# Sine attention followed by a top-two routed mixture of expert layers

A Trainium2 kernel in raw Bass, and a series of changes to it. Each change is traced through the code, then its result is given.

Eight rows of 512 tokens pass through a slot schedule of 32 slots per row, and each engine walks the same slot numbers in its own queue. In every even slot the PE forms two units of attention scores in PSUM, ACT applies the sine to one unit per slot, and once per two units the PE sums values into `o_ps`; projections, transposes and routing of neighbouring rows share `r_ps`. The vector engine does the residuals, norms and dispatch arithmetic, Pool scatters and gathers token rows by expert, and the sync engine moves tiles. Expert jobs run as `gate_up`, `silu`, `hidden` and `down`, partly between the score units and partly in a tail after them. Only counted semaphores order the engines, so each reuse of a PSUM bank or ring buffer depends on a wait for its earlier reader.

## The inputs

The reference program's inputs, by name, type and shape:

~~~text
L0_attn_x: float32 [8, 512, 128]
L0_attn_Wq: float32 [128, 128]
L0_attn_bq: float32 [128]
L0_attn_Wk: float32 [128, 128]
L0_attn_bk: float32 [128]
L0_attn_Wv: float32 [128, 128]
L0_attn_bv: float32 [128]
L0_attn_Wo: float32 [128, 128]
L0_attn_bo: float32 [128]
L0_ffn_Wg_s: float32 [256, 128]
L0_ffn_Wu_s: float32 [256, 128]
L0_ffn_Wd_s: float32 [128, 256]
L0_ffn_Wg: float32 [8, 256, 128]
L0_ffn_Wu: float32 [8, 256, 128]
L0_ffn_Wd: float32 [8, 128, 256]
L0_ffn_Wr: float32 [8, 128]
L0_ffn_rb: float32 [8]
~~~

## The kernel

This version passes the check below. Parts that the changes do not touch are left out, as marked.

~~~python
from contextlib import ExitStack
import numpy as np
import concourse.bass as bass
from concourse import mybir
ALU = mybir.AluOpType
ACT = mybir.ActivationFunctionType
AX = mybir.AxisListType
F32 = mybir.dt.float32
F16 = mybir.dt.float16
U32 = mybir.dt.uint32
I32 = mybir.dt.int32
P = 128
ROWS, SEQ, DM = 8, 512, 128
HEADS, DK = 16, 8
GROUPS, PER = 4, 4
TT = SEQ // P
EXP, HID, CH = 9, 256, 2
ROUTED = EXP - 1
PAD = ROUTED + 6
EPS = 1e-5
GRID = 128.0
MAGIC_K, MAGIC_Q = 1.5 * 2.0 ** 15, 2.0 ** 15
KSCALE = 8.0
QSCALE = (GRID / KSCALE) * 30.0 / (np.sqrt(DK) * 2.0 * np.pi)
SIN_SCALE = -float(np.nextafter(np.float32(2.0 * np.pi / GRID), np.float32(0.0)))
PAIRS = HEADS // 2
SUM_ROW, BACK_ROW = 24, 25
def two_halves(hi, lo):
    bits = np.array([lo, hi], np.float16).view(np.float32)
    return float(bits[0])
TWO_MAGIC_Q = two_halves(MAGIC_Q, MAGIC_Q)
TWO_MAGIC_K = two_halves(MAGIC_K, MAGIC_K)
TWO_BACK_K = -two_halves(-MAGIC_K, -MAGIC_K)
XSCALE, WSCALE = 256.0, 64.0
HSCALE = 16.0
UNSCALE = 1.0 / (XSCALE * WSCALE)
DOWN_UNSCALE = 1.0 / (HSCALE * WSCALE)
WCOLS = 2 * HID + CH * DM
PIECES = WCOLS // P
GU_PIECES, D_PIECES = range(2 * CH), range(2 * CH, PIECES)
TO_WHOLE = 1.5 * 2.0 ** 23
SLOTS = 2 * GROUPS * TT
UNITS = SLOTS // 2
RING = 4
LAG = 4
LAST_SUMS = {0: 14, 2: 15}
TAIL = ROWS * SLOTS
TAIL_SUMS = {0: 14, 1: 15}
S_XT1, S_COPYX1, S_Q, S_SCALEQ, S_K, S_SCALEK, S_V = 1, 2, 3, 4, 8, 9, 11
S_QHI, S_QLO, S_KHI, S_KLO, S_PLACEV, S_KNEG = 5, 6, 10, 12, 13, 13
S_STOREQ, S_LOADQ, S_STOREK, S_LOADK = 7, 12, 14, 20
S_STATS1, S_AGGR1, S_POW1, S_APPLY1, S_ADDBO = 27, 28, 28, 29, 31
S_COPYO, S_OUT, S_RES, S_STATS2, S_AGGR2, S_POW2, S_APPLY2, S_XHI, S_XLO = 3, 6, 7, 8, 9, 9, 11, 14, 15
S_XT2, S_COPYX2, S_ROUTE, S_LOGIT, S_TANH, S_TOP, S_CHOOSE = 16, 17, 19, 20, 20, 21, 22
S_PREFIX, S_DISPATCH, S_SCATTER = 23, 24, 27
E_COPYO, E_OUT, E_RES, E_POW2, E_APPLY2, E_XHI, E_XLO = 1, 4, 5, 6, 8, 11, 13
E_XT2, E_COPYX2, E_ROUTE, E_LOGIT, E_TANH, E_TOP, E_CHOOSE = 16, 17, 20, 21, 21, 23, 25
E_TILES = 26
PLACE_AT = {1: 2, 3: 3, 9: 4, 11: 5, 17: 6, 19: 7}
FIRST_SHIFT = 2
DVE_COPIES = (0, 1, 2)
PREP_FIRST, PREP_EVERY = 12, 4
ROUTE_GROUPS = [(0, 1), (2, 3), (4, 5), (6,)]
DENSE = 7
GROUP_OF = {j: g for g, rows in enumerate(ROUTE_GROUPS) for j in rows}
GTILES = [2 * TT * len(rows) + ROUTED - 1 for rows in ROUTE_GROUPS]
MAXT = max(GTILES)
MAXN = TT * max(len(rows) for rows in ROUTE_GROUPS)
XT, GR, HR, HB, YR = 3, 2, 2, 4, 4
BATCH = 23
SETS = 3
def token_tile(g, j, t):
    return MAXN - TT * len(ROUTE_GROUPS[g]) + TT * ROUTE_GROUPS[g].index(j) + t
def scatter_slot(g, k):
    return SLOTS * (ROUTE_GROUPS[g][-1] + 1) + S_SCATTER + k + k // 2
SCATTERS = [2 * TT * len(rows) for rows in ROUTE_GROUPS]
SHARED, SPARSE, FULL = "shared", "sparse", "full"
# ... lines 78 to 111 left out
JOBS, GU_SLOT = plan()
NJ = len(JOBS)
GU_MAIN = sum(a < TAIL for a in GU_SLOT)
def down_slots():
    out = []
    for d, a in enumerate(GU_SLOT):
        if d < GU_MAIN and a + 6 >= TAIL:
            a = TAIL if a + 6 <= TAIL + 1 else out[-1] + 2
        else:
            a = a + (8 if d >= GU_MAIN else 6)
        out.append(max(a, out[-1]) if out else a)
    return out
D_SLOT = down_slots()
def down_homes():
    out = ["up"] * (GU_MAIN - 1) + ["gate"]
    for a in D_SLOT[GU_MAIN:]:
        out.append("r" if a >= TAIL + E_CHOOSE + 4 and out[-1] == "o" else "o")
    return out
D_HOME = down_homes()
def score_sets():
    busy = [(0, max(PLACE_AT) + 3)] + [(g - 3, d + 3) for g, d in zip(GU_SLOT[:GU_MAIN], D_SLOT)] + [(GU_SLOT[GU_MAIN - 1], TAIL)]
    last, out = {0: -1, 1: -3, 2: -2}, []
    for a in range(TAIL):
        free = [0, 1, 2] if not any(lo <= a <= hi for lo, hi in busy) else [1, 2]
        mine = min(free, key=lambda i: last[i])
        out.append((mine, last[mine] if last[mine] >= 0 else None))
        last[mine] = a
    return out
SCORE_SET = score_sets()
def tile_before(a):
    return max((d for d in range(GU_MAIN) if D_SLOT[d] < a), default=None)
def third_before(a):
    return max((i for i in range(a + 1) if SCORE_SET[i][0] == 0), default=None)
ROUTED_JOBS = [d for d, job in enumerate(JOBS) if job[0] == SPARSE]
RANK = {d: r for r, d in enumerate(ROUTED_JOBS)}
LAST_JOB = {}
for _d, _job in enumerate(JOBS):
    LAST_JOB[_job[:2]] = _d
END = D_SLOT[-1] + 1
def batches():
    return [(g, a, min(a + BATCH, GTILES[g])) for g in range(len(ROUTE_GROUPS)) for a in range(0, GTILES[g], BATCH)]
BATCHES = batches()
LOADS = [(g, k, min(2, GTILES[g] - k)) for g in range(len(ROUTE_GROUPS)) for k in range(0, GTILES[g], 2)]
def load_of(d):
    _, g, t, _, _ = JOBS[d]
    return LOADS.index((g, t - t % 2, min(2, GTILES[g] - t + t % 2)))
LAST_OF_LOAD = {load_of(d): d for d in ROUTED_JOBS}
# ... lines 159 to 166 left out
ROW_SLOT = row_slots()
Y_SLOT = [D_SLOT[d] + 1 for d in ROUTED_JOBS]
LAST_RANK = [RANK[LAST_JOB[SPARSE, g]] for g in range(len(ROUTE_GROUPS))]
# ... lines 170 to 182 left out
GATHER_SLOT = gather_slots()
GATHERS_BEFORE = [sum(SCATTERS[:g]) for g in range(len(ROUTE_GROUPS))]
# ... lines 185 to 189 left out
END = max(END, combine_slot(len(ROUTE_GROUPS) - 1, 0) + TT + 3)
HI_ACT = [d for d in range(NJ) if d >= GU_MAIN]
_gathering = {a for slots in GATHER_SLOT for a in slots}
LO_DVE = [d for d in HI_ACT if GU_SLOT[d] + 2 in _gathering or GATHER_SLOT[-1][-1] <= GU_SLOT[d] <= GATHER_SLOT[-1][-1] + 3]
HI_DVE = [d for d in range(NJ) if d not in HI_ACT]
LO_POOL = [d for d in range(NJ) if d not in LO_DVE]
Y_ACT = [d for d in ROUTED_JOBS if D_SLOT[d] >= TAIL]
READ_DVE = [d for d in range(NJ) if d not in Y_ACT]
# ... lines 198 to 202 left out
GU_AT, D_AT = at(GU_SLOT), at(D_SLOT)
ROWS_AT, Y_AT = at(ROW_SLOT), at(Y_SLOT)
def first_use(g, first):
    return next(a for a, job in zip(GU_SLOT, JOBS) if job[:2] == (SPARSE, g) and job[2] + job[4] > first)
BATCH_AT = at([first_use(g, first) - 2 for g, first, _ in BATCHES])
TURNED = 6
for _j in range(ROWS - TURNED):
    assert GU_SLOT[LAST_JOB[SHARED, _j]] < SLOTS * (_j + TURNED + 1) + S_XT2
def scatters_at(a):
    return [(g, k // (2 * TT), k // 2 % TT, k % 2) for g in range(len(ROUTE_GROUPS))
            for k in range(SCATTERS[g]) if scatter_slot(g, k) == a]
def gathers_at(a):
    return [(g, k // (2 * TT), k // 2 % TT, k % 2) for g in range(len(ROUTE_GROUPS))
            for k, slot in enumerate(GATHER_SLOT[g]) if slot == a]
def combines_at(a):
    return [(g, row) for g, rows in enumerate(ROUTE_GROUPS) for row in range(len(rows)) if combine_slot(g, row) == a]
def combined_rows(g, row):
    return sum(len(rows) for rows in ROUTE_GROUPS[:g]) + row + 1
def prep_at(a):
    e, off = divmod(a - PREP_FIRST, PREP_EVERY)
    return e if 0 <= e < EXP and off == 0 else None
def sine_attention_moe_kernel(nc, x, wq, bq, wk, bk, wv, bv, wo, bo, wgu, wd, wr, rb, ident, out):
    with ExitStack() as ctx:
        def sb(name, shape, dt=F32):
            return ctx.enter_context(nc.sbuf_tensor(name, shape, dt))
        def ps(name, shape):
            return ctx.enter_context(nc.psum_tensor(name, shape, F32))
        def sem(name):
            return ctx.enter_context(nc.semaphore(name))
        def sems(name, n):
            return [sem(f"{name}{i}") for i in range(n)]
        def dram(name, shape, dt):
            return nc.dram_tensor(name, shape, dt, kind="Internal").ap()
        score = [ps(f"score{i}", [P, 2, SEQ]) for i in range(2)]
        tile_ps = ps("tile_ps", [P, 2, SEQ])
        o_ps, r_ps = (ps(n, [P, SEQ]) for n in ("o_ps", "r_ps"))
        sets = [tile_ps, score[0], score[1]]
        tail_sets = [tile_ps] + [sets[SCORE_SET[TAIL - 2 + i][0]] for i in range(2)]
        g_ps, d_ps = tile_ps[:, 0, :], tile_ps[:, 1, :]
        x_all = sb("x_all", [P, ROWS * TT * DM])
        keys = [sb(f"keys{i}", [P, PAIRS, SEQ], F16) for i in range(2)]
        queries = [sb(f"queries{i}", [P, PAIRS, SEQ], F16) for i in range(2)]
        magic, magic_sum, magic_back, two_back = (sb(n, [P, 1]) for n in ("magic", "magic_sum", "magic_back", "two_back"))
        vals = [sb(f"vals{i}", [P, TT, HEADS * 32]) for i in range(2)]
        attn = [sb(f"attn{i}", [P, PER, SEQ]) for i in range(RING)]
        wq_s, wk_s, wv_s, wo_s, id_s = (sb(n, [P, DM]) for n in ("wq_s", "wk_s", "wv_s", "wo_s", "id_s"))
        id16, upper, ones = (sb(n, [P, P], F16) for n in ("id16", "upper", "ones"))
# ... lines 250 to 328 left out
        def x_row(b):
            return x_all[:, b * TT * DM:(b + 1) * TT * DM]
        def x_tile(b, t):
            return x_all[:, (b * TT + t) * DM:(b * TT + t + 1) * DM]
        block = ctx.enter_context(nc.Block())
        def in_chunks(half):
            return half.rearrange("p (c n) -> p c n", c=CH)
        def gu_banks(d):
            if d < GU_MAIN:
                return in_chunks(g_ps[:, 0:HID]), in_chunks(g_ps[:, HID:2 * HID])
            mine = tail_sets[(d - GU_MAIN + 1) % SETS]
            n = JOBS[d][4]
            return tuple(in_chunks(mine[:, k, 0:n * HID]) for k in range(2))
        def first_ring(size):
            return (GU_MAIN % (2 * size) + 1) // 2
        def buffer_of(size, d):
            if d < GU_MAIN:
                return d % (2 * size) // 2
            return (d - GU_MAIN + first_ring(size)) % size
        def cells(ring, d):
# ... lines 349 to 356 left out
        def d_bank(d):
            home = {"up": d_ps, "gate": g_ps, "o": o_ps[:, :], "r": r_ps[:, :]}[D_HOME[d]]
            return home[:, 0:JOBS[d][4] * DM]
        def own(e):
            return ROUTED if e == 0 else e - 1
        def wait_hi(engine, d):
            if d in HI_ACT:
                engine.wait_ge(hi_by_act, HI_ACT.index(d) + 1)
            else:
                engine.wait_ge(hi_by_dve, HI_DVE.index(d) + 1)
        def wait_lo(engine, d):
            if d in LO_DVE:
                engine.wait_ge(lo_by_dve, LO_DVE.index(d) + 1)
            else:
                engine.wait_ge(lo_by_pool, LO_POOL.index(d) + 1)
        def wait_read(engine, d):
            if d in Y_ACT:
                engine.wait_ge(y_copied, Y_ACT.index(d) + 1)
            else:
                engine.wait_ge(d_read, READ_DVE.index(d) + 1)
        def back_rows(g, row):
            return 2 * MAXN if g == len(ROUTE_GROUPS) - 1 else row * 2 * TT
        def gathers_of(g, row):
            return gathered[2 if g == len(ROUTE_GROUPS) - 1 else row]
        def scattered_by(g):
            return 16 * (GATHERS_BEFORE[g] + SCATTERS[g])
        @block.sync
        def _(sync):
            x_tiles = x.rearrange("b (t p) d -> p b t d", p=P)
            out_rows = out.rearrange("b (t p) d -> p b t d", p=P)
            def load_x(b, loaded):
                sync.dma_start(x_row(b).rearrange("p (t d) -> p t d", t=TT), x_tiles[:, b]).then_inc(loaded, 16)
# ... lines 389 to 395 left out
            def store_q(n):
                sync.wait_ge(q_split, n + 1)
                hi, lo = (q_parts[:, i:i + 1, :] for i in range(2))
                sync.dma_start(q_four[:, 0:2], hi.broadcast_to([P, 2, SEQ])).then_inc(q_stored, 16)
                sync.dma_start(q_four[:, 2:4], lo.broadcast_to([P, 2, SEQ])).then_inc(q_stored, 16)
                sync.dma_start(q_three[:, 0:2], hi.broadcast_to([P, 2, SEQ])).then_inc(q_stored, 16)
                sync.dma_start(q_three[:, 2:3], lo).then_inc(q_stored, 16)
            def load_heads(tile, three, four, pairs, loaded):
                for i in range(2):
# ... lines 405 to 413 left out
            def load_keys(n):
                sync.wait_ge(k_stored, 64 * n)
                load_heads(keys[n % 2], k_three, k_four, slice(0, PAIRS), k_loaded)
            def stage_weights(e):
                if e >= 2:
                    sync.wait_ge(w_split, e - 1)
                mine = stage[e % 2]
                sync.dma_start(mine[:, 0:2 * HID], wgu[e]).then_inc(staged[e % 2], 16)
                sync.dma_start(mine[:, 2 * HID:].rearrange("p (c n) -> p c n", c=CH),
                               wd[e].rearrange("(c p) n -> p c n", p=P)).then_inc(staged[e % 2], 16)
            def load_rows(n):
                g, tile, count = LOADS[n]
                sync.wait_ge(scattered, scattered_by(g))
                if n >= XT:
                    sync.wait_ge(gu_done, LAST_OF_LOAD[n - XT] + 1)
                sync.dma_start_transpose(xt[n % XT][:, :, 0:count * P],
                                         x_sorted[g % 2][tile * P:(tile + count) * P, :]).then_inc(xt_loaded[n % XT], 16)
            def clear(i):
                sync.wait_ge(zeroed, 1)
# ... lines 433 to 443 left out
            def store_row(j, count):
                sync.wait_ge(combined, count)
                sync.dma_start(out_rows[:, j], x_row(j).rearrange("p (t d) -> p t d", t=TT)).then_inc(out_stored, 16)
            def store_last(t):
                wait_read(sync, JOBS.index((FULL, DENSE, t, ROUTED - 1, 2)))
                sync.dma_start(out_rows[:, DENSE, t:t + 2], x_all[:, (DENSE * TT + t) * DM:(DENSE * TT + t + 2) * DM].rearrange("p (t d) -> p t d", t=2)).then_inc(out_stored, 16)
            load_x(0, ld_x0)
# ... lines 451 to 493 left out
        def _(pe):
            def xt1(n):
                pe.wait_ge(xn_ready, 2 * n + 2)
                if n == 1 or n == 2:
                    pe.wait_ge(v_ready, n)
                    pe.wait_ge(q_placed, 1)
                if n >= 3:
                    pe.wait_ge(logit_ready, n - 2)
                    pe.wait_ge(pos_ready, sum(rows[-1] <= n - 3 for rows in ROUTE_GROUPS))
                for t in range(TT):
                    mm = pe.transpose(r_ps[:, t * P:(t + 1) * P], xn[:, t, :], id_s[:, :])
                mm.then_inc(xt1_done, 1)
            def project_q(n, bank):
                pe.wait_ge(xt_ready, n + 1)
                pe.matmul(bank, wq_s[:, :], xn_t[:, :], start=True, stop=True).then_inc(q_done, 1)
# ... lines 509 to 512 left out
                    pe.wait_ge(x1_done, n - 1)
                pe.matmul(bank, wk_s[:, :], xn_t[:, :], start=True, stop=True).then_inc(k_done, 1)
            def project_v(n, bank):
                if n:
                    pe.wait_ge(kf_ready, n + 1)
                for t in range(TT):
                    mm = pe.matmul(bank[:, t * P:(t + 1) * P], xn_t[:, t * P:(t + 1) * P], wv_s[:, :],
                                   start=True, stop=True)
                mm.then_inc(v_done, 1)
            def wait_tile_read(a):
                d = tile_before(a)
                if d is None:
                    pe.wait_ge(q_placed, max(PLACE_AT.values()) + 1)
                    pe.wait_ge(k_placed, max(PLACE_AT.values()) + 1)
                else:
                    pe.wait_ge(hid_ready, d + 1)
                    wait_read(pe, d)
            def scores(b, u):
                j, kt, h = u // 2 // TT, u // 2 % TT, u % 2
                if b == 0 and kt == 0:
                    pe.wait_ge(q_placed, 2 * j + h + 1)
                    pe.wait_ge(k_placed, 2 * j + h + 1)
                if b and u == 0:
                    pe.wait_ge(q_loaded, b * 64)
                    pe.wait_ge(k_loaded, b * 64)
                which, user = SCORE_SET[b * SLOTS + u]
                if which == 0:
                    wait_tile_read(b * SLOTS + u)
                if user is not None:
                    pe.wait_ge(sined, user + 1)
                elif u == 1:
                    pe.wait_ge(v_ready, 1)
                for i in range(2):
                    rows = slice(64 * i, 64 * i + 64)
                    mm = pe.matmul(sets[which][:, i, :], keys[b % 2][rows, 2 * j + h, kt * P:(kt + 1) * P],
                                   queries[b % 2][rows, 2 * j + h, :], start=True, stop=True)
                mm.then_inc(scored, 1)
            def sum_values(b, k):
                j, kt = k // TT, k % TT
                pe.wait_ge(sined, b * SLOTS + 2 * k + 2)
                if k == 0:
                    pe.wait_ge(v_ready, b + 1)
                    if b:
                        pe.wait_ge(o_ready, b)
                for i in range(PER):
                    h = (j * PER + i) * 32
                    mm = pe.matmul(o_ps[32 * i:32 * i + 32, :], vals[b % 2][:, kt, h:h + 32], attn[k % RING][:, i, :],
                                   start=(k == 0), stop=(k == UNITS - 1))
                mm.then_inc(summed, 1)
            def project_out(j):
                pe.wait_ge(o_ready, j + 1)
                if j + 2 < ROWS:
                    pe.wait_ge(qf_ready, j + 3)
                else:
                    pe.wait_ge(logit_ready, j)
                    pe.wait_ge(pos_ready, sum(rows[-1] <= j - 1 for rows in ROUTE_GROUPS))
                for t in range(TT):
                    mm = pe.matmul(r_ps[:, t * P:(t + 1) * P], o_t[:, t * P:(t + 1) * P], wo_s[:, :],
                                   start=True, stop=True)
                mm.then_inc(y_done, 1)
            def xt2(j):
                pe.wait_ge(pack_ready, j + 1)
# ... lines 575 to 579 left out
                for half in range(2):
                    for t in range(TT):
                        mm = pe.transpose(turned_rows[:, half * SEQ + t * P:half * SEQ + (t + 1) * P],
                                          x_pack[j % 4][:, t, half * DM:(half + 1) * DM], id16[:, :])
                mm.then_inc(xt2_done, 1)
            def route(j):
                pe.wait_ge(x2t_ready, j + 1)
                x_t = x2_t[j % TURNED]
                for t in range(TT):
# ... lines 589 to 593 left out
                    mm = pe.matmul(here, lo, wr_lo[:, :], start=False, stop=True)
                mm.then_inc(r_done, 1)
            def ranks(g):
                last = ROUTE_GROUPS[g][-1]
                t0 = token_tile(g, ROUTE_GROUPS[g][0], 0)
                picked = mask[g % 2]
                pe.wait_ge(mask_ready, last + 1)
                pe.wait_ge(logit_ready, last + 1)
                pe.matmul(r_ps[:, t0 * ROUTED:(MAXN + 1) * ROUTED], upper[:, :],
                          picked[:, t0:MAXN + 1, :].rearrange("p t e -> p (t e)"), start=True, stop=False, skip_group_check=True)
                for t in range(t0, MAXN):
                    later = MAXN - t
                    mm = pe.matmul(r_ps[:, (t + 1) * ROUTED:(MAXN + 1) * ROUTED].rearrange("p (t e) -> p t e", e=ROUTED), ones[:, :],
                                   picked[:, t:t + 1, :].broadcast_to([P, later, ROUTED]),
                                   start=False, stop=(later == 1), skip_group_check=True)
                mm.then_inc(ranked, 1)
            place_of = {}
            def look_up(g, first, end):
# ... lines 612 to 632 left out
            def gate_up(d):
                kind, row, t, e, n = JOBS[d]
                if kind == SPARSE:
                    load = load_of(d)
                    first = t % 2 * P
                    pe.wait_ge(xt_loaded[load % XT], 16 * (load // XT + 1))
                    halves = [xt[load % XT][:, half, first:first + n * P] for half in range(2)]
                else:
                    pe.wait_ge(x2t_ready, row + 1)
                    halves = [x2_t[row % TURNED][:, half * SEQ + t * P:half * SEQ + (t + n) * P] for half in range(2)]
                pe.wait_ge(w_split, 1 if kind == SHARED else EXP)
                if d >= GU_MAIN + SETS:
                    pe.wait_ge(hid_ready, d - SETS + 1)
                elif d == GU_MAIN:
                    pe.wait_ge(sined, TAIL - 1)
                elif d == GU_MAIN + 1:
                    pe.wait_ge(sined, TAIL)
                elif d:
                    pe.wait_ge(hid_ready, min(d, GU_MAIN))
                if d < GU_MAIN and third_before(GU_SLOT[d]) is not None:
                    pe.wait_ge(sined, third_before(GU_SLOT[d]) + 1)
                if d == GU_MAIN + SETS - 1:
                    wait_read(pe, GU_MAIN - 2)
                    wait_read(pe, GU_MAIN - 1)
                alone = d < GU_MAIN
                look_ahead(d, GU_PIECES if alone else range(0, CH))
                banks = gu_banks(d)
                for k in GU_PIECES:
                    if k == CH and alone:
                        look_ahead(d + 1, GU_PIECES if d + 1 < GU_MAIN else range(0, CH))
# ... lines 663 to 665 left out
                    for m, span in spans:
# ... lines 667 to 671 left out
                        mm = pe.matmul(here, lo_part, hi, start=False, stop=True)
                mm.then_inc(gu_done, 1)
            def down(d):
                kind, row, t, e, n = JOBS[d]
                if D_HOME[d] == "gate":
                    pe.wait_ge(hid_ready, GU_MAIN)
                elif D_HOME[d] == "o":
                    pe.wait_ge(o_ready, ROWS)
# ... lines 680 to 682 left out
                if D_HOME[d] in D_HOME[:d]:
                    wait_read(pe, d - 1 - D_HOME[:d][::-1].index(D_HOME[d]))
                look_ahead(d, D_PIECES)
                his, los = cells(hid_hi, d), cells(hid_lo, d)
                for m in range(n):
                    here = d_bank(d)[:, m * DM:(m + 1) * DM]
                    for c in range(CH):
# ... lines 690 to 695 left out
                        mm = pe.matmul(here, hi, lo_part, start=False, stop=(c == CH - 1))
                mm.then_inc(down_done, 1)
            def put_heads(bank, hi_place, lo_place, pair, halves):
                pe.matmul(bank, hi_place[:, pair, :], halves[:, 0, :], start=True, stop=False)
                pe.matmul(bank, lo_place[:, pair, :], halves[:, 1, :], start=False, stop=True).then_inc(put_done, 1)
            def put_keys(pair, bank):
                put_heads(bank, put_k_hi, put_k_lo, pair, first_k)
            def put_queries(pair, bank):
                put_heads(bank, put_q_hi, put_q_lo, pair, first_q)
# ... lines 705 to 720 left out
            for a in range(END + 1):
# ... lines 722 to 736 left out
                if a in PLACE_AT:
                    pair = PLACE_AT[a]
                    pe.wait_ge(k_placed, pair)
                    put_keys(pair, g_ps)
                    pe.wait_ge(q_placed, pair)
                    put_queries(pair, d_ps)
                if tail == E_OUT:
# ... lines 744 to 773 left out
        def _(act):
# ... lines 775 to 785 left out
                act.wait_ge(k_done, n + 1)
                if n:
                    act.wait_ge(k_split, n)
                act.activation(kf[:, :], bank, ACT.Identity, bias=bks[:, 0:1], scale=KSCALE).then_inc(kf_ready, 1)
            def sine(b, u):
                k = u // 2
                act.wait_ge(scored, b * SLOTS + u + 1)
                if b or k >= RING:
                    act.wait_ge(summed, b * UNITS + k - RING + 1)
                act.activation(attn[k % RING][:, 2 * (u % 2):2 * (u % 2) + 2, :], sets[SCORE_SET[b * SLOTS + u][0]][:, :, :], ACT.Sin,
                               scale=SIN_SCALE).then_inc(sined, 1)
            def copy_o(j):
                act.wait_ge(summed, j * UNITS + UNITS)
                if j:
                    act.wait_ge(y_done, j)
                act.activation(o_t[:, :], o_ps[:, :], ACT.Copy).then_inc(o_ready, 1)
            def copy_x2(j):
                act.wait_ge(xt2_done, j + 1)
                act.activation(x2_t[j % TURNED][:, :], r_ps[:, :].bitcast(F16), ACT.Copy).then_inc(x2t_ready, 1)
# ... lines 805 to 807 left out
            def silu(d):
                act.wait_ge(gu_done, d + 1)
                if d >= GR:
                    act.wait_ge(hid_ready, d - GR + 1)
                act.activation(in_chunks(gate[d % GR][:, 0:JOBS[d][4] * HID]), gu_banks(d)[0], ACT.Silu, scale=UNSCALE).then_inc(gate_ready, 1)
            def hidden_hi(d):
                act.wait_ge(hid_ready, d + 1)
                act.wait_ge(down_done, last_in_cells(HB, d) + 1)
                act.activation(cells(hid_hi, d), cells(hid, d), ACT.Copy).then_inc(hi_by_act, 1)
# ... lines 817 to 835 left out
            for pair, bank in enumerate((r_ps[:, :], score[1][:, 1, :])):
                act.wait_ge(put_done, 3 + pair)
                act.activation(queries[0][:, pair, :], bank, ACT.Identity, bias=q_rest[:, 0:1], scale=1.0).then_inc(q_placed, 1)
            for a in range(END + 1):
                b, s = divmod(a, SLOTS)
# ... lines 841 to 873 left out
        def _(dve):
            def norm_stats(n, which):
                for t in range(TT):
                    ins = dve.bn_stats(stats[which][:, t, :], x_tile(n, t))
                ins.then_inc(stats_done[which], 1)
            def copy_xt(n):
                dve.wait_ge(xt1_done, n + 1)
# ... lines 881 to 892 left out
            def copy_o(j):
                dve.wait_ge(summed, j * UNITS + UNITS)
                if j:
                    dve.wait_ge(y_done, j)
                dve.tensor_copy(o_t[:, :], o_ps[:, :]).then_inc(o_ready, 1)
            def copy_x2(j):
                dve.wait_ge(xt2_done, j + 1)
                dve.tensor_copy(x2_t[j % TURNED][:, :], r_ps[:, :].bitcast(F16)).then_inc(x2t_ready, 1)
            def norm_aggr(n, which):
                dve.wait_ge(stats_done[which], n + 1)
                for t in range(TT):
                    ins = dve.bn_aggr(mv[which][:, t, :], stats[which][:, t, :])
                ins.then_inc(mv_done[which], 1)
                dve.wait_ge(mv_done[which], n + 1)
                if which == 0:
                    dve.tensor_scalar(var_eps[0][:, :], mv[0][:, :, 1], EPS, None, ALU.add).then_inc(var_ready[0], 1)
# ... lines 909 to 917 left out
            def norm_second(n, tiles):
                dve.wait_ge(rstd_ready[1], n + 1)
                for t in tiles:
                    ins = dve.tensor_scalar(xs[:, t, :], x_tile(n, t), mv[1][:, t, 0:1], rstd[1][:, t:t + 1], ALU.subtract, ALU.mult)
                ins.then_inc(xs_ready, 1)
# ... lines 923 to 959 left out
            def place_keys(pair, bank):
                dve.wait_ge(put_done, 1 + pair if pair < 2 else 2 * pair + 1)
                dve.tensor_scalar(keys[0][:, pair, :], bank, k_rest[:, 0:1], None, ALU.add).then_inc(k_placed, 1)
            def place_queries(pair, bank):
                dve.wait_ge(put_done, 2 * pair + 2)
                dve.tensor_scalar(queries[0][:, pair, :], bank, q_rest[:, 0:1], None, ALU.add).then_inc(q_placed, 1)
            def magic_queries(par):
                dve.memset(queries[par][:, :, :].rearrange("p h t -> p (h t)").bitcast(F32), TWO_MAGIC_Q).then_inc(magic_rows, 1)
# ... lines 968 to 976 left out
            def residual(j):
                dve.wait_ge(y_done, j + 1)
                dve.wait_ge(res_ready, j + 1)
                dve.tensor_tensor(x_row(j), r_ps[:, :], x_row(j), ALU.add).then_inc(x1_done, 1)
                dve.wait_ge(x1_done, j + 1)
            def pack_hi(j):
                dve.wait_ge(xs_ready, 2 * j + 2)
                if j == 0:
                    dve.wait_ge(consts, 3)
                if j >= 4:
                    dve.wait_ge(scattered, scattered_by(GROUP_OF[j - 4]))
                    dve.wait_ge(xt2_done, j - 3)
                dve.tensor_copy(x_pack[j % 4][:, :, 0:DM], xs[:, :, :]).then_inc(x_hi_ready, 1)
            def pack_lo(j):
                dve.wait_ge(x_hi_ready, j + 1)
                mine = x_pack[j % 4]
                dve.tensor_tensor(mine[:, :, DM:2 * DM], xs[:, :, :], mine[:, :, 0:DM], ALU.subtract).then_inc(pack_ready, 1)
            def logits(j):
                dve.wait_ge(r_done, j + 1)
                bias = rb_s[:, :].unsqueeze(1).broadcast_to([P, TT, ROUTED])
                dve.scalar_tensor_tensor(out=logit[:, :, :], in0=r_ps[:, 0:TT * ROUTED].rearrange("p (t e) -> p t e", t=TT),
                                         scalar=UNSCALE, in1=bias, op0=ALU.mult, op1=ALU.add).then_inc(logit_ready, 1)
            def top_two(j):
                step = 4 * j
                dve.wait_ge(tanh_ready, j + 1)
                dve.tensor_scalar(prob[:, :, 0:ROUTED], tanh_z[:, :, :], 0.5 * DOWN_UNSCALE, 0.5 * DOWN_UNSCALE, ALU.mult, ALU.add).then_inc(top_step, 1)
                dve.wait_ge(top_step, step + 1)
                for t in range(TT):
                    ins = dve.max(top8[:, t, :], prob[:, t, 0:ROUTED])
                ins.then_inc(top_step, 1)
                dve.wait_ge(top_step, step + 2)
                dve.tensor_copy(wanted[:, :, 0:2], top8[:, :, 0:2]).then_inc(top_step, 1)
            def choose(j):
                g = GROUP_OF.get(j, len(ROUTE_GROUPS))
                t0 = token_tile(g, j, 0) if j in GROUP_OF else 0
                step = 4 * j
                dve.wait_ge(top_step, step + 3)
                for t in range(TT):
                    ins = dve.match_replace(rest[:, t, :], wanted[:, t, :], prob[:, t, :], -2.0)
                ins.then_inc(top_step, 1)
                dve.wait_ge(top_step, step + 4)
                if j in GROUP_OF:
                    dve.tensor_scalar(mask[g % 2][:, t0:t0 + TT, :], rest[:, :, 0:ROUTED], -1.5, None, ALU.is_lt).then_inc(mask_ready, 1)
                dve.scalar_tensor_tensor(out=weight[g % 2][:, t0:t0 + TT, :], in0=rest[:, :, 0:ROUTED], scalar=-1.5,
                                         in1=prob[:, :, 0:ROUTED], op0=ALU.is_lt, op1=ALU.mult).then_inc(weight_ready, 1)
            def settle(g, k):
                dve.wait_ge(place_step, 13 * g + k)
# ... lines 1024 to 1041 left out
            def places(g):
                tiles = slice(token_tile(g, ROUTE_GROUPS[g][0], 0), MAXN)
                dve.wait_ge(pos_ready, g + 1)
                dve.scalar_tensor_tensor(out=chosen[:, tiles, :], in0=pos[:, tiles, :], scalar=1.0, in1=mask[g % 2][:, tiles, :],
                                         op0=ALU.add, op1=ALU.mult).then_inc(place_step, 1)
                settle(g, 8)
                dve.tensor_reduce(far[:, tiles], chosen[:, tiles, :], AX.X, ALU.max)
                dve.tensor_reduce(both[:, tiles], chosen[:, tiles, :], AX.X, ALU.add).then_inc(place_step, 1)
                settle(g, 9)
                dve.scalar_tensor_tensor(out=place[g][0][:, tiles], in0=both[:, tiles], scalar=-1.0, in1=far[:, tiles],
                                         op0=ALU.add, op1=ALU.subtract)
                dve.tensor_scalar(place[g][1][:, tiles], far[:, tiles], -1.0, None, ALU.add).then_inc(places_ready, 1)
            def tile_experts(g):
                nt = GTILES[g]
                ends = scan[3][0:1, ROUTED:].unsqueeze(1).broadcast_to([1, nt, ROUTED])
                dve.tensor_tensor(started[0:1, 0:nt, :], ends, tile_no[0:1, 0:nt].unsqueeze(2).broadcast_to([1, nt, ROUTED]), ALU.is_le).then_inc(place_step, 1)
                settle(g, 10)
                dve.tensor_reduce(passed[0:1, 0:nt], started[0:1, 0:nt, :], AX.X, ALU.add).then_inc(place_step, 1)
                settle(g, 11)
                dve.tensor_scalar(expert[g][0:1, 0:nt], passed[0:1, 0:nt], float(ROUTED - 1), float(P), ALU.min, ALU.mult).then_inc(experts_ready, 1)
            def shares(g):
                t0 = token_tile(g, ROUTE_GROUPS[g][0], 0)
                tiles, n = slice(t0, MAXN), MAXN - t0
                w = weight[g % 2][:, tiles, :]
                dve.tensor_tensor(is_far[:, tiles, :], chosen[:, tiles, :], far[:, tiles].unsqueeze(2).broadcast_to([P, n, ROUTED]), ALU.is_equal).then_inc(place_step, 1)
                settle(g, 12)
                dve.tensor_tensor(far_w[:, tiles, :], is_far[:, tiles, :], w, ALU.mult).then_inc(place_step, 1)
                settle(g, 13)
                dve.tensor_tensor(near_w[:, tiles, :], w, far_w[:, tiles, :], ALU.subtract).then_inc(shares_ready, 1)
                dve.tensor_reduce(share[g][1][:, tiles], far_w[:, tiles, :], AX.X, ALU.add)
                dve.wait_ge(shares_ready, 2 * g + 1)
                dve.tensor_reduce(share[g][0][:, tiles], near_w[:, tiles, :], AX.X, ALU.add).then_inc(shares_ready, 1)
            def hidden(d):
                dve.wait_ge(gate_ready, d + 1)
                before_it = last_in_cells(HR, d)
                if before_it is not None:
                    wait_lo(dve, before_it)
                dve.scalar_tensor_tensor(out=cells(hid, d), in0=gu_banks(d)[1], scalar=UNSCALE * HSCALE, in1=in_chunks(gate[d % GR][:, 0:JOBS[d][4] * HID]),
                                         op0=ALU.mult, op1=ALU.mult).then_inc(hid_ready, 1)
                if d in HI_ACT:
                    return
                dve.wait_ge(hid_ready, d + 1)
                before_it = last_in_cells(HB, d)
                if before_it is not None:
                    dve.wait_ge(down_done, before_it + 1)
                dve.tensor_copy(cells(hid_hi, d), cells(hid, d)).then_inc(hi_by_dve, 1)
            def hidden_lo(d):
                wait_hi(dve, d)
                dve.tensor_tensor(cells(hid_lo, d), cells(hid, d), cells(hid_hi, d), ALU.subtract).then_inc(lo_by_dve, 1)
            def read_down(d):
# ... lines 1092 to 1101 left out
                if kind == SHARED:
                    dve.wait_ge(x1_done, row + 1)
                    dve.scalar_tensor_tensor(out=mine, in0=here, scalar=DOWN_UNSCALE, in1=mine, op0=ALU.mult, op1=ALU.add).then_inc(d_read, 1)
                    return
                dve.wait_ge(weight_ready, ROWS)
                wait_read(dve, JOBS.index((FULL, row, t, e - 1, 2) if e else (SHARED, row, t, None, 2)))
                for m in range(2):
                    ins = dve.scalar_tensor_tensor(out=x_tile(row, t + m), in0=here[:, m * DM:(m + 1) * DM], scalar=weight[len(ROUTE_GROUPS) % 2][:, t + m, e:e + 1],
# ... lines 1110 to 1164 left out
            for a in range(END + 1):
                b, s = divmod(a, SLOTS)
                tail = a - TAIL
                ahead = s - FIRST_SHIFT if b == 0 else s
                for i in D_AT.get(a, ()):
                    if i in READ_DVE:
                        read_down(i)
                for i in GU_AT.get(a - 3, ()):
                    if i in LO_DVE:
                        hidden_lo(i)
                if 1 <= b < ROWS:
                    if s == S_RES:
                        residual(b - 1)
                    if s == S_XLO:
                        pack_lo(b - 1)
                    if s == S_TOP:
                        top_two(b - 1)
                for i in GU_AT.get(a, ()) if b < ROWS else GU_AT.get(a - 1, ()):
                    if b < ROWS or i >= GU_MAIN:
                        hidden(i)
                if a in PLACE_AT:
                    place_keys(PLACE_AT[a], g_ps)
                    place_queries(PLACE_AT[a], d_ps)
                if a == 0:
                    dve.wait_ge(ld_x1, 16)
                    norm_stats(1, 0)
# ... lines 1191 to 1224 left out
                        dve.wait_ge(ld_x, 16 * (b + 1))
                        norm_stats(b + 2, 0)
                    if s == S_AGGR1:
                        norm_aggr(b + 2, 0)
                    if s in (S_APPLY1, S_APPLY1 + 1):
                        norm_first(b + 2, (0, 1) if s == S_APPLY1 else (2, 3))
                if 1 <= b < ROWS:
                    j = b - 1
                    last = j in GROUP_OF and ROUTE_GROUPS[GROUP_OF[j]][-1] == j
                    if s == S_STATS2:
                        norm_stats(j, 1)
                    if s == S_AGGR2:
                        norm_aggr(j, 1)
                    if s in (S_APPLY2, S_APPLY2 + 1):
                        norm_second(j, (0, 1) if s == S_APPLY2 else (2, 3))
                    if s == S_XHI:
                        pack_hi(j)
                    if s == S_LOGIT:
                        logits(j)
                    if s == S_CHOOSE:
                        choose(j)
                    if last and s == S_DISPATCH:
                        parts(GROUP_OF[j])
                    if last and s == S_DISPATCH + 1:
                        places(GROUP_OF[j])
                    if last and s == S_DISPATCH + 2:
                        tile_experts(GROUP_OF[j])
                    if last and s == S_DISPATCH + 7:
                        shares(GROUP_OF[j])
                if tail == E_RES:
                    residual(ROWS - 1)
                    norm_stats(ROWS - 1, 1)
                    norm_aggr(ROWS - 1, 1)
                if tail in (E_APPLY2, E_APPLY2 + 1):
                    norm_second(ROWS - 1, (0, 1) if tail == E_APPLY2 else (2, 3))
                if tail == E_XHI:
                    pack_hi(ROWS - 1)
# ... lines 1262 to 1278 left out
        def _(pool):
            def inv_sqrt(n, which):
                pool.wait_ge(var_ready[which], n + 1)
                pool.tensor_tensor(rstd[which][:, :], var_eps[which][:, :], minus_half[:, :], ALU.pow).then_inc(rstd_ready[which], 1)
            def add_bo(n):
                pool.wait_ge(xn_ready, 2 * n + 2)
# ... lines 1285 to 1291 left out
            def hidden_lo(d):
                wait_hi(pool, d)
                pool.tensor_tensor(cells(hid_lo, d), cells(hid, d), cells(hid_hi, d), ALU.subtract).then_inc(lo_by_pool, 1)
            def scatter(g, row, t, c):
                j = ROUTE_GROUPS[g][row]
                tile = token_tile(g, j, t)
                if (row, t, c) == (0, 0, 0):
                    pool.wait_ge(places_ready, g + 1)
                    pool.wait_ge(cleared, 32)
                pool.indirect_dma_start(out=x_sorted[g % 2], out_offset=bass.IndirectOffsetOnAxis(ap=place[g][c][:, tile:tile + 1], axis=0),
                                        in_=x_pack[j % 4][:, t, :], in_offset=None).then_inc(scattered, 16)
            def gather(g, row, t, c):
                j = ROUTE_GROUPS[g][row]
                tile = token_tile(g, j, t)
                if (row, t, c) == (0, 0, 0):
                    for i in range(YR):
                        pool.wait_ge(y_stored[i], 16 * len(range(i, LAST_RANK[g] + 1, YR)))
                if (t, c) == (0, 0) and 0 < g < len(ROUTE_GROUPS) - 1:
                    pool.wait_ge(combined, combined_rows(g - 1, row))
                pool.indirect_dma_start(out=y_back[:, back_rows(g, row) + 2 * t + c, :], out_offset=None, in_=y_sorted[g % 2],
                                        in_offset=bass.IndirectOffsetOnAxis(ap=place[g][c][:, tile:tile + 1], axis=0)).then_inc(gathers_of(g, row), 16)
# ... lines 1313 to 1363 left out
def kernel(L0_attn_x, L0_attn_Wq, L0_attn_bq, L0_attn_Wk, L0_attn_bk, L0_attn_Wv, L0_attn_bv, L0_attn_Wo, L0_attn_bo,
# ... lines 1365 to 1383 left out
    args = [nc.dram_tensor(n, a.shape, mybir.dt.from_np(a.dtype), kind="ExternalInput").ap() for n, a in arrays.items()]
    out = nc.dram_tensor("out", (ROWS, SEQ, DM), F32, kind="ExternalOutput").ap()
# ... lines 1386 to 1388 left out
~~~

## The check

Each version is built for the chip and then run in the instruction-level simulator with its race detector on. The run must end, and the outputs must be finite and agree with the reference within bounds. A version can fail by a data race (a PSUM bank conflict among them), a semaphore race, a deadlock, NaN or inf, wrong values, a read of memory that it has not written, or a refusal by the build. The simulator fills memory that was never written with NaN and refuses most reads of bytes that still belong to an earlier tile.

## Change 1, to the kernel above

~~~diff
--- before.py
+++ after.py
@@ -128,20 +128,6 @@
         out.append("r" if a >= TAIL + E_CHOOSE + 4 and out[-1] == "o" else "o")
     return out
 D_HOME = down_homes()
-def score_sets():
-    busy = [(0, max(PLACE_AT) + 3)] + [(g - 3, d + 3) for g, d in zip(GU_SLOT[:GU_MAIN], D_SLOT)] + [(GU_SLOT[GU_MAIN - 1], TAIL)]
-    last, out = {0: -1, 1: -3, 2: -2}, []
-    for a in range(TAIL):
-        free = [0, 1, 2] if not any(lo <= a <= hi for lo, hi in busy) else [1, 2]
-        mine = min(free, key=lambda i: last[i])
-        out.append((mine, last[mine] if last[mine] >= 0 else None))
-        last[mine] = a
-    return out
-SCORE_SET = score_sets()
-def tile_before(a):
-    return max((d for d in range(GU_MAIN) if D_SLOT[d] < a), default=None)
-def third_before(a):
-    return max((i for i in range(a + 1) if SCORE_SET[i][0] == 0), default=None)
 ROUTED_JOBS = [d for d, job in enumerate(JOBS) if job[0] == SPARSE]
 RANK = {d: r for r, d in enumerate(ROUTED_JOBS)}
 LAST_JOB = {}
@@ -237,7 +223,6 @@
         tile_ps = ps("tile_ps", [P, 2, SEQ])
         o_ps, r_ps = (ps(n, [P, SEQ]) for n in ("o_ps", "r_ps"))
         sets = [tile_ps, score[0], score[1]]
-        tail_sets = [tile_ps] + [sets[SCORE_SET[TAIL - 2 + i][0]] for i in range(2)]
         g_ps, d_ps = tile_ps[:, 0, :], tile_ps[:, 1, :]
         x_all = sb("x_all", [P, ROWS * TT * DM])
         keys = [sb(f"keys{i}", [P, PAIRS, SEQ], F16) for i in range(2)]
@@ -336,7 +321,7 @@
         def gu_banks(d):
             if d < GU_MAIN:
                 return in_chunks(g_ps[:, 0:HID]), in_chunks(g_ps[:, HID:2 * HID])
-            mine = tail_sets[(d - GU_MAIN + 1) % SETS]
+            mine = sets[(d - GU_MAIN + 1) % SETS]
             n = JOBS[d][4]
             return tuple(in_chunks(mine[:, k, 0:n * HID]) for k in range(2))
         def first_ring(size):
@@ -519,14 +504,6 @@
                     mm = pe.matmul(bank[:, t * P:(t + 1) * P], xn_t[:, t * P:(t + 1) * P], wv_s[:, :],
                                    start=True, stop=True)
                 mm.then_inc(v_done, 1)
-            def wait_tile_read(a):
-                d = tile_before(a)
-                if d is None:
-                    pe.wait_ge(q_placed, max(PLACE_AT.values()) + 1)
-                    pe.wait_ge(k_placed, max(PLACE_AT.values()) + 1)
-                else:
-                    pe.wait_ge(hid_ready, d + 1)
-                    wait_read(pe, d)
             def scores(b, u):
                 j, kt, h = u // 2 // TT, u // 2 % TT, u % 2
                 if b == 0 and kt == 0:
@@ -535,16 +512,13 @@
                 if b and u == 0:
                     pe.wait_ge(q_loaded, b * 64)
                     pe.wait_ge(k_loaded, b * 64)
-                which, user = SCORE_SET[b * SLOTS + u]
-                if which == 0:
-                    wait_tile_read(b * SLOTS + u)
-                if user is not None:
-                    pe.wait_ge(sined, user + 1)
+                if b or u >= 2:
+                    pe.wait_ge(sined, b * SLOTS + u - 1)
                 elif u == 1:
                     pe.wait_ge(v_ready, 1)
                 for i in range(2):
                     rows = slice(64 * i, 64 * i + 64)
-                    mm = pe.matmul(sets[which][:, i, :], keys[b % 2][rows, 2 * j + h, kt * P:(kt + 1) * P],
+                    mm = pe.matmul(score[h][:, i, :], keys[b % 2][rows, 2 * j + h, kt * P:(kt + 1) * P],
                                    queries[b % 2][rows, 2 * j + h, :], start=True, stop=True)
                 mm.then_inc(scored, 1)
             def sum_values(b, k):
@@ -649,8 +623,6 @@
                     pe.wait_ge(sined, TAIL)
                 elif d:
                     pe.wait_ge(hid_ready, min(d, GU_MAIN))
-                if d < GU_MAIN and third_before(GU_SLOT[d]) is not None:
-                    pe.wait_ge(sined, third_before(GU_SLOT[d]) + 1)
                 if d == GU_MAIN + SETS - 1:
                     wait_read(pe, GU_MAIN - 2)
                     wait_read(pe, GU_MAIN - 1)
@@ -792,7 +764,7 @@
                 act.wait_ge(scored, b * SLOTS + u + 1)
                 if b or k >= RING:
                     act.wait_ge(summed, b * UNITS + k - RING + 1)
-                act.activation(attn[k % RING][:, 2 * (u % 2):2 * (u % 2) + 2, :], sets[SCORE_SET[b * SLOTS + u][0]][:, :, :], ACT.Sin,
+                act.activation(attn[k % RING][:, 2 * (u % 2):2 * (u % 2) + 2, :], score[u % 2][:, :, :], ACT.Sin,
                                scale=SIN_SCALE).then_inc(sined, 1)
             def copy_o(j):
                 act.wait_ge(summed, j * UNITS + UNITS)
@@ -1172,13 +1144,6 @@
                 for i in GU_AT.get(a - 3, ()):
                     if i in LO_DVE:
                         hidden_lo(i)
-                if 1 <= b < ROWS:
-                    if s == S_RES:
-                        residual(b - 1)
-                    if s == S_XLO:
-                        pack_lo(b - 1)
-                    if s == S_TOP:
-                        top_two(b - 1)
                 for i in GU_AT.get(a, ()) if b < ROWS else GU_AT.get(a - 1, ()):
                     if b < ROWS or i >= GU_MAIN:
                         hidden(i)
@@ -1231,6 +1196,8 @@
                 if 1 <= b < ROWS:
                     j = b - 1
                     last = j in GROUP_OF and ROUTE_GROUPS[GROUP_OF[j]][-1] == j
+                    if s == S_RES:
+                        residual(j)
                     if s == S_STATS2:
                         norm_stats(j, 1)
                     if s == S_AGGR2:
@@ -1239,8 +1206,12 @@
                         norm_second(j, (0, 1) if s == S_APPLY2 else (2, 3))
                     if s == S_XHI:
                         pack_hi(j)
+                    if s == S_XLO:
+                        pack_lo(j)
                     if s == S_LOGIT:
                         logits(j)
+                    if s == S_TOP:
+                        top_two(j)
                     if s == S_CHOOSE:
                         choose(j)
                     if last and s == S_DISPATCH:
~~~

The change replaces the `SCORE_SET` rotation over three PSUM sets with alternation between `score[0]` and `score[1]`, and moves `residual`, `pack_lo` and `top_two` behind `hidden` in the vector engine's slot order. Two things are to be checked: whether the `sined` waits in `scores` and `gate_up` cover every reuse of `score[0]` and `score[1]`, and whether the new vector order leaves no circular wait between engines.

`scores` now writes `score[h]` with `h = u % 2`, and `sine` reads `score[u % 2]`. Each unit therefore reuses the set of the unit two before it. `sined` rises once per `sine`, and `pe.wait_ge(sined, b * SLOTS + u - 1)` is met only after that earlier unit was read. In `gate_up`, `sets[(d - GU_MAIN + 1) % SETS]` gives `score[0]` to job `GU_MAIN` and `score[1]` to the next. Their last units are 254 and 255, and the waits are `TAIL - 1` = 255 and `TAIL` = 256. Every reuse is covered.

On the vector engine `hidden` now precedes `residual` at slot 7, `pack_lo` at 15 and `top_two` at 21. It waits for `gate_ready`, which `silu` raises after `gate_up` on the PE. The PE needs `x1_done` for the key projection at `S_K` = 8 and `pack_ready` in `xt2` at `S_XT2` = 16, each one slot later. `top_step` serves `top_two` and `choose` on the vector engine itself. So `hidden` waits for no call that now stands behind it.

Verdict: it passes the check.

Result: the version passed the check.

## Change 2, on top of change 1

~~~diff
--- before.py
+++ after.py
@@ -1144,6 +1144,13 @@
                 for i in GU_AT.get(a - 3, ()):
                     if i in LO_DVE:
                         hidden_lo(i)
+                if 1 <= b < ROWS:
+                    if s == S_RES:
+                        residual(b - 1)
+                    if s == S_XLO:
+                        pack_lo(b - 1)
+                    if s == S_TOP:
+                        top_two(b - 1)
                 for i in GU_AT.get(a, ()) if b < ROWS else GU_AT.get(a - 1, ()):
                     if b < ROWS or i >= GU_MAIN:
                         hidden(i)
~~~

The change adds a block ahead of the `hidden` loop in the vector engine's slot order that calls `residual`, `pack_lo` and `top_two` for row `b - 1`. Two things are to be checked: whether `x_row(j)` receives `r_ps` exactly once with `x1_done` advancing once per row, and whether the increments of `pack_ready` and `top_step` match the counts their waiters use.

The version it starts from already calls `residual(j)`, `pack_lo(j)` and `top_two(j)` in the later `if 1 <= b < ROWS` block, with `j = b - 1`. The added block calls them for `b - 1` too, so each runs twice per row.

Take row 0 at b = 1, s = 7. The first `residual(0)` waits for `y_done` 1 and `res_ready` 1, adds `r_ps` into `x_row(0)` and raises `x1_done` to 1. The key projection holds at `pe.wait_ge(x1_done, n - 1)`, which is 1 for n = 2. `r_ps` is the only PSUM operand of `residual`, so this count hands the bank to that matmul. The second `residual(0)` finds its two waits already met and reads `r_ps` while the PE may write it. The PSUM page of the Trainium skill states that such a pair on one bank and quadrant collides without arbitration.

`pack_ready` would also rise by two per row, and `top_step` by seven where `step = 4 * j` allows four. Those calls stand at slots 15 and 21, behind slot 7, so the race on `r_ps` comes first.

Verdict: it fails with a data race.

Result: the version failed with a data race.

~~~text
PsumBankConflict: PSUM bank conflict (core 0): DVE READ(r_ps) and the earlier PE WRITE(r_ps) both use PSUM bank 7, partitions 0-31, and nothing orders them: the earlier instruction is PE instruction #222 and engine DVE is only synchronized with PE instructions through #213. Two engines may not access one 2048-byte PSUM bank within the same 32-partition quadrant at the same time, reads included and whether or not their bytes overlap (here partitions 0-127 on PE and 0-127 on DVE): the bank is one single-ported RAM per partition and the hardware does not arbitrate. On trn2 the NEFF runs to completion and NRT reports TRAINIUM_NC_ERROR_TYPE_PSUM_COLLISION (NRT_EXEC_COMPLETED_WITH_ERR, code 1004), a colliding read can return corrupted data and a colliding Activation or DVE write is mostly dropped; measured for every pairing of a PE write, an Activation read or write and a DVE read or write in one block, clean across quadrants and across banks. Order the two with a semaphore wait, or put them on different banks. (neuron-cc's scheduler fences such pairs, in a pass concourse does not run; Tile serializes the accesses to each PSUM bank.)
[cut]
~~~

## Change 3, on top of change 1

~~~diff
--- before.py
+++ after.py
@@ -46,13 +46,13 @@
 LAST_SUMS = {0: 14, 2: 15}
 TAIL = ROWS * SLOTS
 TAIL_SUMS = {0: 14, 1: 15}
-S_XT1, S_COPYX1, S_Q, S_SCALEQ, S_K, S_SCALEK, S_V = 1, 2, 3, 4, 8, 9, 11
-S_QHI, S_QLO, S_KHI, S_KLO, S_PLACEV, S_KNEG = 5, 6, 10, 12, 13, 13
-S_STOREQ, S_LOADQ, S_STOREK, S_LOADK = 7, 12, 14, 20
+S_XT1, S_COPYX1, S_Q, S_SCALEQ, S_K, S_SCALEK, S_V = 1, 2, 3, 4, 9, 10, 11
+S_QHI, S_QLO, S_KHI, S_KLO, S_PLACEV, S_KNEG = 5, 6, 11, 12, 13, 14
+S_STOREQ, S_LOADQ, S_STOREK, S_LOADK = 7, 12, 15, 20
 S_STATS1, S_AGGR1, S_POW1, S_APPLY1, S_ADDBO = 27, 28, 28, 29, 31
 S_COPYO, S_OUT, S_RES, S_STATS2, S_AGGR2, S_POW2, S_APPLY2, S_XHI, S_XLO = 3, 6, 7, 8, 9, 9, 11, 14, 15
-S_XT2, S_COPYX2, S_ROUTE, S_LOGIT, S_TANH, S_TOP, S_CHOOSE = 16, 17, 19, 20, 20, 21, 22
-S_PREFIX, S_DISPATCH, S_SCATTER = 23, 24, 27
+S_XT2, S_COPYX2, S_ROUTE, S_LOGIT, S_TANH, S_TOP, S_CHOOSE = 17, 18, 20, 21, 21, 22, 23
+S_PREFIX, S_DISPATCH, S_SCATTER = 25, 26, 28
 E_COPYO, E_OUT, E_RES, E_POW2, E_APPLY2, E_XHI, E_XLO = 1, 4, 5, 6, 8, 11, 13
 E_XT2, E_COPYX2, E_ROUTE, E_LOGIT, E_TANH, E_TOP, E_CHOOSE = 16, 17, 20, 21, 21, 23, 25
 E_TILES = 26
@@ -118,7 +118,7 @@
         if d < GU_MAIN and a + 6 >= TAIL:
             a = TAIL if a + 6 <= TAIL + 1 else out[-1] + 2
         else:
-            a = a + (8 if d >= GU_MAIN else 6)
+            a = a + 6
         out.append(max(a, out[-1]) if out else a)
     return out
 D_SLOT = down_slots()
~~~

The change moves the key-projection, second-transpose, routing and dispatch steps to later slots within a row and issues tail `down` products six slots after `gate_up`. Two things are to be checked: whether every write of `r_ps` in the shifted order waits for the reader of its previous contents, and whether `shares(g)` is issued for every group before its combine reads `share[g]`.

On the PE the `r_ps` writes `xt2`, `route` and `ranks` now stand at slots 17, 20 and 25, in an unchanged sequence. `route` waits for `x2t_ready` j + 1, the copy of the transposed rows, and `ranks` for `logit_ready` last + 1, the read in `logits`. Those handovers hold.

`shares` is called under `s == S_DISPATCH + 7`. `S_DISPATCH` is now 26, so the test asks for slot 33, while `b, s = divmod(a, SLOTS)` with `SLOTS` = 32 never gives more than 31. `shares` is issued for no group.

`settle(g, k)` waits for `place_step` at 13 * g + k. `tile_experts` brings a group to 11, and `shares` alone adds steps 12 and 13. Group 0 therefore leaves 11. In group 1, at row 3, step k raises the count to 11 + k while `settle(1, k)` asks for 13 + k, two short from its first call. Any further increment stands behind that wait in the vector engine's own queue. `hidden` and `read_down` stop with it, so `hi_by_dve` and `d_read` freeze, Pool holds in `wait_hi`, and the PE holds in `wait_read`. Nothing can move.

Verdict: it deadlocks.

Result: the version deadlocked.

~~~text
DeadlockException: Deadlock detected!
simulate(): machine quiescent with 20 timeline(s) still parked — deadlock:
  core 0 I-10064: parked on SemWait { wait: SyncWait { sync_type: semaphore, id: 171, ant_name: Some("place_step"), wait_mode: sem_ge_imm, wait_value: Some(14), wait_reg: None }, receive_overhead_ns: 7 }
  core 0 I-10066: parked on DeviceAcquire { device: Engine { engine: DVE, component: WAIT_STAGE }, role: OTHER, parts: DeviceParts { mask: 65535, mode: 0 } }
  core 0 I-10068: parked on DeviceAcquire { device: Engine { engine: DVE, component: WAIT_STAGE }, role: OTHER, parts: DeviceParts { mask: 65535, mode: 0 } }
  core 0 I-10070: parked on DeviceAcquire { device: Engine { engine: DVE, component: WAIT_STAGE }, role: OTHER, parts: DeviceParts { mask: 65535, mode: 0 } }
[cut]
~~~

## Change 4, on top of change 1

~~~diff
--- before.py
+++ after.py
@@ -118,7 +118,7 @@
         if d < GU_MAIN and a + 6 >= TAIL:
             a = TAIL if a + 6 <= TAIL + 1 else out[-1] + 2
         else:
-            a = a + (8 if d >= GU_MAIN else 6)
+            a = a + 6
         out.append(max(a, out[-1]) if out else a)
     return out
 D_SLOT = down_slots()
@@ -128,6 +128,20 @@
         out.append("r" if a >= TAIL + E_CHOOSE + 4 and out[-1] == "o" else "o")
     return out
 D_HOME = down_homes()
+def score_sets():
+    busy = [(0, max(PLACE_AT) + 3)] + [(g - 3, d + 3) for g, d in zip(GU_SLOT[:GU_MAIN], D_SLOT)] + [(GU_SLOT[GU_MAIN - 1], TAIL)]
+    last, out = {0: -1, 1: -3, 2: -2}, []
+    for a in range(TAIL):
+        free = [0, 1, 2] if not any(lo <= a <= hi for lo, hi in busy) else [1, 2]
+        mine = min(free, key=lambda i: last[i])
+        out.append((mine, last[mine] if last[mine] >= 0 else None))
+        last[mine] = a
+    return out
+SCORE_SET = score_sets()
+def tile_before(a):
+    return max((d for d in range(GU_MAIN) if D_SLOT[d] < a), default=None)
+def third_before(a):
+    return max((i for i in range(a + 1) if SCORE_SET[i][0] == 0), default=None)
 ROUTED_JOBS = [d for d, job in enumerate(JOBS) if job[0] == SPARSE]
 RANK = {d: r for r, d in enumerate(ROUTED_JOBS)}
 LAST_JOB = {}
@@ -764,7 +778,7 @@
                 act.wait_ge(scored, b * SLOTS + u + 1)
                 if b or k >= RING:
                     act.wait_ge(summed, b * UNITS + k - RING + 1)
-                act.activation(attn[k % RING][:, 2 * (u % 2):2 * (u % 2) + 2, :], score[u % 2][:, :, :], ACT.Sin,
+                act.activation(attn[k % RING][:, 2 * (u % 2):2 * (u % 2) + 2, :], sets[SCORE_SET[b * SLOTS + u][0]][:, :, :], ACT.Sin,
                                scale=SIN_SCALE).then_inc(sined, 1)
             def copy_o(j):
                 act.wait_ge(summed, j * UNITS + UNITS)
@@ -1196,8 +1210,6 @@
                 if 1 <= b < ROWS:
                     j = b - 1
                     last = j in GROUP_OF and ROUTE_GROUPS[GROUP_OF[j]][-1] == j
-                    if s == S_RES:
-                        residual(j)
                     if s == S_STATS2:
                         norm_stats(j, 1)
                     if s == S_AGGR2:
@@ -1206,12 +1218,8 @@
                         norm_second(j, (0, 1) if s == S_APPLY2 else (2, 3))
                     if s == S_XHI:
                         pack_hi(j)
-                    if s == S_XLO:
-                        pack_lo(j)
                     if s == S_LOGIT:
                         logits(j)
-                    if s == S_TOP:
-                        top_two(j)
                     if s == S_CHOOSE:
                         choose(j)
                     if last and s == S_DISPATCH:
~~~

The change shortens the tail `down` delay to six slots, restores the `SCORE_SET` tables, makes `sine` index its source through them, and removes the vector loop's per-row `residual`, `pack_lo` and `top_two` calls. Two things are to be checked: whether `sine` reads the set that `scores` wrote for the same unit, and whether `x1_done`, `pack_ready` and `top_step` reach every count awaited.

`scores` writes `score[h]` with `h = u % 2`, while `sine` now reads `sets[SCORE_SET[b * SLOTS + u][0]]`. `score_sets` marks slots 0 to `max(PLACE_AT) + 3` = 22 busy, so units 0 to 22 alternate between sets 1 and 2 and agree with `scores`. At unit 23 set 0 is free and least recently used, so `sine` reads `tile_ps` although `scores` wrote `score[1]`.

`tile_ps` holds `g_ps` and `d_ps`. `place_keys` reads `g_ps` for pair 7 from slot 19, raising `k_placed` to 8. The ACT read of unit 23 waits only for `scored` 24 and `summed` 11 - 4 + 1 = 8. The PE asks for `k_placed` 8 first at unit 25, so `scored` 24 carries no order after that placement. ACT and the vector engine can read the same bank together, which the PSUM page of the Trainium skill counts as a collision, reads included.

The second place fails too: rows 0 to 6 lose `residual`, `pack_lo` and `top_two`, so `xt2(0)` never finds `pack_ready` 1. That stands in row 1; unit 23 lies in row 0 and is met first.

Verdict: it fails with a data race.

Result: the version failed with a data race.

~~~text
PsumBankConflict: PSUM bank conflict (core 0): Activation READ(tile_ps) and the earlier DVE READ(tile_ps) both use PSUM bank 4, partitions 0-31, and nothing orders them: the earlier instruction is DVE instruction #93 and engine Activation is only synchronized with DVE instructions through #86. Two engines may not access one 2048-byte PSUM bank within the same 32-partition quadrant at the same time, reads included and whether or not their bytes overlap (here partitions 0-127 on DVE and 0-127 on Activation): the bank is one single-ported RAM per partition and the hardware does not arbitrate. On trn2 the NEFF runs to completion and NRT reports TRAINIUM_NC_ERROR_TYPE_PSUM_COLLISION (NRT_EXEC_COMPLETED_WITH_ERR, code 1004), a colliding read can return corrupted data and a colliding Activation or DVE write is mostly dropped; measured for every pairing of a PE write, an Activation read or write and a DVE read or write in one block, clean across quadrants and across banks. Order the two with a semaphore wait, or put them on different banks. (neuron-cc's scheduler fences such pairs, in a pass concourse does not run; Tile serializes the accesses to each PSUM bank.)
[cut]
~~~

## Change 5, on top of change 1

~~~diff
--- before.py
+++ after.py
@@ -118,7 +118,7 @@
         if d < GU_MAIN and a + 6 >= TAIL:
             a = TAIL if a + 6 <= TAIL + 1 else out[-1] + 2
         else:
-            a = a + (8 if d >= GU_MAIN else 6)
+            a = a + 6
         out.append(max(a, out[-1]) if out else a)
     return out
 D_SLOT = down_slots()
@@ -128,6 +128,20 @@
         out.append("r" if a >= TAIL + E_CHOOSE + 4 and out[-1] == "o" else "o")
     return out
 D_HOME = down_homes()
+def score_sets():
+    busy = [(0, max(PLACE_AT) + 3)] + [(g - 3, d + 3) for g, d in zip(GU_SLOT[:GU_MAIN], D_SLOT)] + [(GU_SLOT[GU_MAIN - 1], TAIL)]
+    last, out = {0: -1, 1: -3, 2: -2}, []
+    for a in range(TAIL):
+        free = [0, 1, 2] if not any(lo <= a <= hi for lo, hi in busy) else [1, 2]
+        mine = min(free, key=lambda i: last[i])
+        out.append((mine, last[mine] if last[mine] >= 0 else None))
+        last[mine] = a
+    return out
+SCORE_SET = score_sets()
+def tile_before(a):
+    return max((d for d in range(GU_MAIN) if D_SLOT[d] < a), default=None)
+def third_before(a):
+    return max((i for i in range(a + 1) if SCORE_SET[i][0] == 0), default=None)
 ROUTED_JOBS = [d for d, job in enumerate(JOBS) if job[0] == SPARSE]
 RANK = {d: r for r, d in enumerate(ROUTED_JOBS)}
 LAST_JOB = {}
~~~

The change issues tail `down` products six slots after `gate_up` and adds the module-level `score_sets`, `tile_before` and `third_before` definitions. Two things are to be checked: whether the waits around tail `down` cover `hid_hi`, `hid_lo` and the previous reader of `d_bank(d)`, and whether `score` is still written by `scores` and read by `sine` through the same index.

A tail `down` now stands at `GU_SLOT[d]` + 6, and `max(a, out[-1])` keeps the products in job order. `hidden_hi(d)` waits for `hid_ready` d + 1 and for `down_done` of the last job in its cell before it writes `hid_hi`, and `hidden_lo(d)` starts with `wait_hi`. `wait_hi` and `wait_lo` read their counts from the index of d in `HI_ACT`, `LO_DVE` or `LO_POOL`, lists that every engine shares. For the bank, `down` waits through `wait_read` for the nearest earlier job with an equal `D_HOME`, on `y_copied` or `d_read` as its reader requires, and home "o" also waits for `o_ready` at `ROWS`. `D_HOME` is rebuilt from the new slots and the waits follow it. Home "r" starts at `TAIL + E_CHOOSE + 4`, so its first job's `hidden` stands at `TAIL` + 24 or later, behind `logits` at `E_LOGIT` = 21 in the vector queue. So operands and bank are guarded.

`scores` writes `score[h]` with `h = u % 2`, and `sine` reads `score[u % 2]`. `scored` orders the write before the read, and the `sined` wait orders the next write of that set after it. `SCORE_SET` is computed once when the module loads; `scores`, `sine`, `gate_up` and `gu_banks` name none of the three additions. They add no instruction.

Verdict: it passes the check.

Result: the version passed the check.
